# A change to a kernel

A Trainium2 kernel in raw Bass. Each change is traced through the code before it is run; then its result is given, and at the end why.

## The inputs

The reference program's inputs, by name, type and shape:

~~~text
x: float32 [2048, 256]
adj: float32 [2048, 2048]
L0_gnn_W1: float32 [256, 256]
L0_gnn_b1: float32 [256]
L0_gnn_W3: float32 [256, 256]
L0_gnn_b3: float32 [256]
L0_gnn_Wf: float32 [256, 256]
L0_gnn_bf: float32 [256]
L0_ffn_gate_w: float32 [256, 8]
L0_ffn_W1: float32 [8, 256, 1024]
L0_ffn_W2: float32 [8, 1024, 256]
L0_ffn_W3: float32 [8, 256, 1024]
~~~

## The kernel

This version passes the check below. Parts that the changes do not touch are left out, as marked.

~~~python
import concourse.bass as bass
from concourse import mybir
from concourse.alu_op_type import AluOpType as ALU
from contextlib import ExitStack
F32 = mybir.dt.float32
F32R = mybir.dt.float32r
BF16 = mybir.dt.bfloat16
I32 = mybir.dt.int32
U32 = mybir.dt.uint32
ACT = mybir.ActivationFunctionType
AX = mybir.AxisListType
def gnn_and_routed_ffn(nc, x, adj, W1, b1, W3, b3, Wf, bf, gate_w, EW1, EW2, EW3, out):
    P = nc.NUM_PARTITIONS
    N, D = x.shape
    E, _, H = EW1.shape
    KD = D // P
    KH = H // P
    NT = N // P
    CT = 4
    NC = NT // CT
    CW = CT * P
    TOPK = 2
    TILES = (TOPK * N + E * (P - 1)) // P
    EPS = 1e-5
    HW = 512
    RING = 3
    YR = 3
    TURN = 6
    assert TILES % YR == 0 and (TILES - 3) % TURN == 0 and NT * E == P and KD == 2
    table = nc.dram_tensor("ffn_in_rows", (N + P, D), F32).ap()
    ctx = ExitStack()
    with ctx:
        def sem(name):
            return ctx.enter_context(nc.semaphore(name))
        KB = 1024
        arena = ctx.enter_context(nc.sbuf_tensor("arena", [P, 202 * KB // 4], F32))
        base = 16512
        def at(name, shape, dtype, kb):
            return nc.alloc_sbuf_tensor_at(name, shape, dtype, offset=base + int(kb * KB))
        adj_s = at("adj_s", [P, NT, N], F32, 0)
        x_in = at("x_in", [P, NT, D], F32, 112)
        Z = at("Z", [P, 2, NT, D], F32R, 128)
# ... lines 43 to 63 left out
        EWS = 12 * H
# ... lines 65 to 72 left out
        def sb(name, shape, dt):
            return ctx.enter_context(nc.sbuf_tensor(name, shape, dt))
        ident = sb("ident", [P, P], F32)
        iota = sb("iota", [P, P], F32)
        tri = sb("tri", [P, P], BF16)
        ones_b = sb("ones_b", [P, P], BF16)
        bf_parts = sb("bf_parts", [2, D], F32R)
        one_rows = sb("one_rows", [2, P], F32R)
        gw = sb("gw", [P, KD, E], F32)
        bT = sb("bT", [P, 2, KD], F32)
        m_run = sb("m_run", [P, CT + 1, E], F32)
        pcol = sb("pcol", [P, 1], F32)
        idx = sb("idx", [P, TILES], I32)
        wt = sb("wt", [P, TILES], F32)
        idx_st = sb("idx_st", [P, YR, 1], I32)
        used = [0]
        def cut(*shape):
            n = 1
            for s in shape:
                n *= s
            v = route[:, used[0]:used[0] + n]
            used[0] += n
            if len(shape) == 1:
                return v
            names = " ".join("abcd"[:len(shape)])
            return v.rearrange(f"p ({names}) -> p {names}", **dict(zip("abcd", shape)))
        stats = sb("stats", [P, CT, 6], F32)
        mv = sb("mv", [P, CT, 2], F32)
        std = sb("std", [P, CT], F32)
        rstd = sb("rstd", [P, CT], F32)
        m8 = cut(CT, E)
        ix8 = cut(CT, E).bitcast(U32)
        oh = cut(2, CT, E)
        ohpos = cut(2, CT, E)
        idxf = cut(2, CT)
        dlt = cut(CT)
        ex = cut(CT)
        wk = cut(2, CT)
        gsl = cut(2 * CT).bitcast(I32)
        qi = cut(2 * CT).bitcast(I32)
        si = cut(2 * CT).bitcast(I32)
        qf = cut(2 * CT)
        sf = cut(2 * CT)
        posk = cut(2, CT)
        cnt = cut(E)
        cnt_i = cut(E).bitcast(I32)
        tl = cut(2, E)
        end = cut(E)
        sq = cut(2)
        vcol = sb("vcol", [P, NT], F32)
        eq_q = sb("eq_q", [P, E], F32)
        kq = sb("kq", [P, 1], F32)
        bf_sign = sb("bf_sign", [2, 1], F32)
        m_bf = sb("m_bf", [P, 3, CT * E], BF16)
        whi = sb("whi", [P, 2, 2 * CT], F32R)
        info = at("info", [P, 2, P], F32, 184)
        sel = at("sel", [P, P], F32, 185)
        tmp_j = at("tmp_j", [P, 8 * P], F32, 186)
        oh_q2 = at("oh_q2", [P, 2, P], F32R, 190)
        oh_s2 = at("oh_s2", [P, 2, 3 * P], F32R, 191)
        oh_m2 = at("oh_m2", [P, 2, P], F32, 194)
        te_i = sb("te_i", [1, TILES + 2], I32)
        te_f = sb("te_f", [1, 4, TILES + 1], F32)
        bank = [ctx.enter_context(nc.psum_tensor(f"bank{i}", [P, HW], F32)) for i in range(8)]
        acc = [[bank[0], bank[1]], [bank[2], bank[3]]]
        tp = [bank[4], bank[5]]
        sm = [bank[6], bank[7]]
        x_p = [bank[2], bank[3]]
        info_p = bank[5]
        gate_p = bank[4][:, 0:CT * E]
        pos_p = bank[4][:, CT * E:2 * CT * E]
        cnt_p = bank[0][:, 0:E]
        sel_p = bank[1][:, 0:TILES]
        wt_p = bank[2][:, 0:TILES]
        def token_bank(c, i):
            return (sm + acc[c % 2])[i]
        def oh_slot(c, n):
            m = 2 * CT * c + n
            four = c >= NC - 2
            used = m - 1 if not four or (c == NC - 2 and n < 2) else m - 3
            q, mask, s3 = (oh_q, oh_m, oh_s) if not four or n % 4 < 2 else (oh_q2, oh_m2, oh_s2)
            return q[:, n % 2, :], mask[:, n % 2, :], s3[:, n % 2, :], used
        up_p = bank[0:4]
        heT_p = bank[4:6]
        y_p = bank[6]
        xe_p = bank[7]
        s_const = sem("s_const")
        s_zero = sem("s_zero")
        s_x = [sem(f"s_x_in{g}") for g in range(NC)]
        s_w1 = sem("s_W1_in")
        s_w = sem("s_weights_in")
        s_adj = [sem("s_adj_even"), sem("s_adj_odd")]
        s_pool = sem("s_pool_own")
        s_alone = sem("s_alone")
        s_dve = sem("s_dve_own")
        s_sqrt = sem("s_sqrt")
        s_var = sem("s_var")
        s_xn = sem("s_xn")
        s_xtp = sem("s_xT_psum")
        s_xt = sem("s_xT")
        s_xtlo = sem("s_xT_lo")
        s_w1s = sem("s_W1_split")
        s_zp = sem("s_z_psum")
        s_zhi = sem("s_z_hi")
        s_zlo = sem("s_z_lo")
        s_tp = sem("s_adjT_psum")
        s_hi = sem("s_ring_hi")
        s_lo = sem("s_ring_lo")
        s_adjT = sem("s_adjT")
# ... lines 182 to 184 left out
        s_hlo = sem("s_hT_lo")
        s_w3s = sem("s_W3_split")
        s_z2p = sem("s_z2_psum")
        s_z2 = sem("s_z2")
        s_up = sem("s_u_psum")
        s_th = sem("s_tanh")
        s_xres = sem("s_x_res")
        s_x1 = sem("s_x1")
        s_xn1 = sem("s_xn1")
        s_x1st = sem("s_x1_stored")
        s_xn1st = sem("s_xn1_stored")
        s_gate = sem("s_gate_psum")
        s_bf = sem("s_bf_parts")
        s_dlt = sem("s_gap")
        s_idxf = sem("s_choices")
        s_exp = sem("s_exp")
        s_m = sem("s_chosen")
        s_pos = sem("s_pos_psum")
        s_oh = sem("s_onehots")
        s_mask = sem("s_slot_mask")
        s_ohw = sem("s_weighted_onehots")
        s_inf = sem("s_info_mm")
        s_qs = sem("s_slot_of_choice")
        s_te = sem("s_tile_experts")
        s_whi = sem("s_expert_w_hi")
        s_cnt = sem("s_counts_psum")
        s_sel = sem("s_select")
        s_selp = sem("s_slots_psum")
        s_slots = sem("s_slots")
        s_raw = [sem(f"s_raw{i}") for i in range(3)]
        s_ew = sem("s_expert_w")
        s_xg = [sem(f"s_xg{i}") for i in range(YR)]
        s_xs = sem("s_xs")
        s_xep = sem("s_xe_psum")
        s_xehi = sem("s_xe_hi")
        s_xelo = sem("s_xe_lo")
        s_ab = sem("s_up_psum")
        s_sil = sem("s_silu")
        s_he = sem("s_he")
        s_hep = sem("s_heT_psum")
        s_hehi = sem("s_heT_hi")
        s_helo = sem("s_heT_lo")
        s_yp = sem("s_y_psum")
        s_y = sem("s_y")
        s_sc = sem("s_y_added")
        SLOTS = [NT + (10 if c == NC - 2 else 2) for c in range(NC)]
        HOT = [[NT + k for k in ((10, 10, 11, 11, 12, 12, 13, 13) if c == NC - 2 else (3, 4, 6, 7, 9, 10, 12, 13))]
               for c in range(NC)]
        STEPS = HOT[-1][-1] + 2
        S1 = NC * NT
        block = ctx.enter_context(nc.Block())
        def static(v):
            return isinstance(v, int)
        def expert_load(sp, e, n):
            w = (EW1, EW3, EW2)[n]
            k = (KD, KD, KH)[n]
            one = w[bass.ds(e, 1), :, :].rearrange("o (k p) d -> p (o k) d", k=k)
            sp.dma_start(w_raw[:, n, :].rearrange("p (k d) -> p k d", k=k), one).then_inc(s_raw[n], 16)
        def ew_part(buf, n, lo):
            o = buf * EWS
            if n == 2:
                return ew[:, o + 8 * H + 2 * H * lo:o + 8 * H + 2 * H * (lo + 1)]
            v = ew[:, o + 4 * H * lo:o + 4 * H * (lo + 1)].rearrange("p (k d) -> p k d", k=KD)
            return v[:, :, n * H:(n + 1) * H]
        def raw_part(n):
            raw = w_raw[:, n, :]
            return raw if n == 2 else raw.rearrange("p (k d) -> p k d", k=KD)
        def plan_of(engine, j):
            v = engine.value_load(te_i[0:1, bass.ds(j, 1)], min_val=0, max_val=12 * E * E - 1)
            return v % E, v // E % E, v // (E * E) % 4, v // (4 * E * E)
        def refill(engine, plan, n, third):
            e, _, _, fill = plan
            for buf in range(2):
                with engine.If(fill == buf + 1):
                    third(e + 1, buf, n)
        @block.sync
        def _(sp):
            xv = x.rearrange("(t p) d -> p t d", p=P)
            adj_rows = adj.rearrange("(t p) n -> t p n", p=P)
            def x_load(g):
                sp.dma_start(x_in[:, CT * g:CT * (g + 1), :], xv[:, CT * g:CT * (g + 1), :]).then_inc(s_x[g], 16)
            def weight_load(i, w, done):
                sp.dma_start(Wg[:, i, :, :], w.rearrange("(k p) d -> p k d", p=P)).then_inc(done, 16)
            x_load(0)
            weight_load(0, W1, s_w1)
            for t in range(NT):
                if t >= 2:
                    sp.wait_ge(s_adj[t % 2], 16 * (t // 2))
                if CT <= t < CT + NC - 1:
                    x_load(t - CT + 1)
                if t == CT + NC:
                    weight_load(1, W3, s_w)
                    weight_load(2, Wf, s_w)
# ... lines 278 to 286 left out
            def residual(c):
                sp.dma_start(x_res[:, :, :], xv[:, CT * c:CT * (c + 1), :]).then_inc(s_xres, 16)
# ... lines 289 to 313 left out
        def _(pool):
            own = [0]
            def settle(ins):
                own[0] += 1
                ins.then_inc(s_pool, 1)
                pool.wait_ge(s_pool, own[0])
            settle(nc.gpsimd.memset(ident[:, :], 0.0))
            nc.gpsimd.affine_select(out=ident[:, :], in_=ident[:, :], compare_op=ALU.not_equal, fill=1.0, base=0,
                                    pattern=[[-1, P]], channel_multiplier=1).then_inc(s_const, 1)
            nc.gpsimd.memset(zero_rows[:, :], 0.0).then_inc(s_const, 1)
            settle(nc.gpsimd.memset(ones_b[:, :], 1.0))
            settle(nc.gpsimd.affine_select(out=tri[:, :], in_=ones_b[:, :], compare_op=ALU.is_gt, fill=0.0, base=0,
                                           pattern=[[1, P]], channel_multiplier=-1))
            nc.gpsimd.iota(iota[:, :], pattern=[[1, P]], base=0, channel_multiplier=0,
# ... lines 328 to 333 left out
            settle(nc.gpsimd.memset(eq_q[:, :], 1.0))
            settle(nc.gpsimd.affine_select(out=eq_q[:, :], in_=eq_q[:, :], compare_op=ALU.is_ge, fill=0.0, base=0,
                                           pattern=[[-NT, E]], channel_multiplier=1))
            settle(nc.gpsimd.affine_select(out=eq_q[:, :], in_=eq_q[:, :], compare_op=ALU.is_ge, fill=0.0,
                                           base=NT - 1, pattern=[[NT, E]], channel_multiplier=-1)
                   )
# ... lines 340 to 347 left out
            def split(e, n):
                pool.wait_ge(s_raw[n], 16 * (e + 1))
                nc.gpsimd.tensor_scalar(ew_part(e, n, 0), raw_part(n), 1.0, 0.0, ALU.mult, ALU.add).then_inc(s_whi, 1)
                pool.wait_ge(s_whi, 3 * e + n + 1)
                nc.gpsimd.tensor_tensor(ew_part(e, n, 1), raw_part(n), ew_part(e, n, 0).bitcast(F32),
                                        ALU.subtract).then_inc(s_ew, 1)
# ... lines 354 to 372 left out
            def wait_now(which, value):
                pool.wait_ge(which, value)
                pool.sem_inc(s_alone, 1)
            def add_rows(j, u):
                wait_now(s_y, j + 1)
                if not (static(j) and j == 0):
                    wait_now(s_sc, 16 * j)
                nc.gpsimd.indirect_dma_start(
                    out=out[:, :], out_offset=bass.IndirectOffsetOnAxis(ap=idx_st[:, u, :], axis=0),
                    in_=y_st[:, u, :], in_offset=None, bounds_check=N + P - 1,
                    compute_op=ALU.add).then_inc(s_sc, 16)
# ... lines 384 to 396 left out
        def _(act):
            def roots(n):
                act.wait_ge(s_var, n)
                nc.scalar.activation(std[:, :], mv[:, :, 1], ACT.Sqrt).then_inc(s_sqrt, 1)
            def x_T(t):
                act.wait_ge(s_xtp, t + 1)
                if t >= 2:
                    act.wait_ge(s_zp, t - 1)
                nc.scalar.copy(xTs[:, t % 2, 0, :, :], x_p[t % 2][:, 0:D].rearrange("p (k n) -> p k n", k=KD)
                               ).then_inc(s_xt, 1)
            def z1_hi(t):
                act.wait_ge(s_zp, t + 1)
                nc.scalar.copy(Z[:, 0, t, :], sm[t % 2][:, 0:D]).then_inc(s_zhi, 1)
            def hi_of_block(s):
# ... lines 411 to 415 left out
                if layer == 0:
# ... lines 417 to 419 left out
                    nc.scalar.copy(blk, src).then_inc(s_adjT, 1)
                else:
                    nc.scalar.copy(dst, blk).then_inc(s_hi, 1)
            def hidden1(c, f):
                act.wait_ge(s_mm, NT * (c + 1))
                if c == 0:
                    act.wait_ge(s_zero, 32)
                    act.wait_ge(s_bf, 1)
                else:
                    act.wait_ge(s_z2p, CT * c)
                for out_f in (hTs[:, 0, f, :], hTf[:, 1, f, :]):
                    last = nc.scalar.activation(out_f, acc[c % 2][f][:, :], ACT.Relu, bias=bT[:, 0, f:f + 1])
                last.then_inc(s_h1, 1)
            def hidden2(c):
                act.wait_ge(s_mm, S1 + NT * (c + 1))
                if c >= 2:
                    act.wait_ge(s_up, CT * (c - 1))
                else:
                    act.wait_ge(s_z2p, NT)
                for f in range(KD):
                    last = nc.scalar.activation(hT[:, c % 2, f, :], acc[c % 2][f][:, :], ACT.Relu,
                                                bias=bT[:, 1, f:f + 1])
                last.then_inc(s_h2, 1)
            def z_hi(t):
                act.wait_ge(s_z2, t + 1)
                act.wait_ge(s_mm, S1 - NT + t + 1)
                nc.scalar.copy(Z[:, 0, t, :], z2[:, t, :]).then_inc(s_zhi, 1)
            def token_work(c, k):
                if k in (3, 4):
                    for i in (2 * k - 6, 2 * k - 5):
                        act.wait_ge(s_up, CT * c + i + 1)
                        if c >= 1:
                            act.wait_ge(s_x1st, 16 * c)
                        nc.scalar.activation(x1[:, i, :], token_bank(c, i)[:, 0:D], ACT.Tanh).then_inc(s_th, 1)
                if k == 7:
                    roots(NC + c + 1)
                if k in (10, 11):
                    for i in (2 * k - 20, 2 * k - 19):
                        act.wait_ge(s_xtp, NT + CT * c + i + 1)
                        nc.scalar.copy(xT[:, i, :, :],
                                       token_bank(c, i)[:, 0:D].rearrange("p (k n) -> p k n", k=KD)).then_inc(s_xt, 1)
                if k == NT:
                    act.wait_ge(s_dlt, c + 1)
                    nc.scalar.activation(ex[:, :], dlt[:, :], ACT.Exp).then_inc(s_exp, 1)
                for n in range(2 * CT):
                    if k == HOT[c][n] + 1:
                        _, mask, s3, _ = oh_slot(c, n)
                        act.wait_ge(s_mask, 2 * CT * c + n + 1)
                        for a in range(2):
                            last = nc.scalar.activation(s3[:, (a + 1) * P:(a + 2) * P], mask, ACT.Copy, scale=whi[:, a, n:n + 1].bitcast(F32))
                        last.then_inc(s_ohw, 1)
            roots(1)
            x_T(0)
            x_T(1)
            z1_hi(0)
            for s in range(2 * S1):
                layer, c, jb = s // S1, s % S1 // NT, s % NT
                if s == S1:
                    act.wait_ge(s_adjT, S1)
                hi_of_block(s)
                if s < NT - CT and s % CT == 1:
                    roots(2 + s // CT)
                if s == CT:
                    act.wait_ge(s_const, 2)
                    for rows in (table, out):
                        act.dma_start(rows[N:N + P, :], zero_rows[:, :]).then_inc(s_zero, 16)
                if s < NT - 1:
                    if s < NT - 2:
                        x_T(s + 2)
                    z1_hi(s + 1)
                if NT <= s < S1 + NT and jb in (1, 2):
                    hidden1(s // NT - 1, jb - 1)
                if jb == 1 and s > S1 + NT:
                    hidden2(c - 1)
                if layer == 0 and c == NC - 1 and 2 <= jb < NT - CT + 2:
                    z_hi(jb - 2)
                if layer == 1 and c == 0 and 7 <= jb < 7 + CT:
                    z_hi(NT - CT + jb - 7)
                if layer == 1 and c >= 2:
                    token_work(c - 2, NT + jb)
                if layer == 1 and c >= 1:
                    token_work(c - 1, jb)
            hidden2(NC - 1)
            for k in range(NT):
                token_work(NC - 2, NT + k)
                token_work(NC - 1, k)
            for k in range(NT, STEPS):
                token_work(NC - 1, k)
            act.wait_ge(s_exp, NC)
            nc.scalar.activation(dlt[:, :], ex[:, :], ACT.Silu).then_inc(s_alone, 1)
            def xe_hi(j):
                act.wait_ge(s_xep, j + 1)
                if not (static(j) and j == 0):
                    act.wait_ge(s_ab, 2 * j)
                nc.scalar.copy(xeT[:, 0, :, :], xe_p[:, 0:D].rearrange("p (k n) -> p k n", k=KD)).then_inc(s_xehi, 1)
            def y_out(j, u):
                act.wait_ge(s_yp, j + 1)
                if not static(j) or j >= YR:
                    act.wait_ge(s_sc, 16 * (j - YR + 1))
                nc.scalar.copy(idx_st[:, u, :], idx[:, bass.ds(j, 1)])
                nc.scalar.activation(y_st[:, u, :], y_p[:, 0:D], ACT.Copy,
                                     scale=wt[:, bass.ds(j, 1)]).then_inc(s_y, 1)
            def third_hi(e, buf, n):
                act.wait_ge(s_raw[n], 16 * (e + 1))
                nc.scalar.copy(ew_part(buf, n, 0), raw_part(n)).then_inc(s_whi, 1)
            def tile(j, u, plan=None):
                for h in range(2):
                    if plan:
                        refill(nc.scalar, plan, h, third_hi)
                    act.wait_ge(s_ab, 2 * j + h + 1)
                    if not (static(j) and j == 0):
                        act.wait_ge(s_he, 2 * j + h - 1)
                    nc.scalar.activation(sil[:, h, :], up_p[h][:, :], ACT.Silu).then_inc(s_sil, 1)
                if not (static(j) and j == TILES - 1):
                    xe_hi(j + 1)
                if not (static(j) and j == 0):
                    y_out(j - 1, (u - 1) % YR)
                for h in range(2):
                    act.wait_ge(s_hep, 2 * j + h + 1)
                    nc.scalar.copy(heT[:, 0, CT * h:CT * (h + 1), :],
                                   heT_p[h][:, :].rearrange("p (k n) -> p k n", k=CT)).then_inc(s_hehi, 1)
            def guarded(j, u):
                plan = plan_of(nc.scalar, j)
                with nc.scalar.If(plan[2] == 1):
                    tile(j, u, plan)
                with nc.scalar.If(plan[2] == 2):
                    y_out(j - 1, (u - 1) % YR)
                refill(nc.scalar, plan, 2, third_hi)
            xe_hi(0)
            act.wait_ge(s_te, 1)
            tile(0, 0)
            act.wait_ge(s_ew, 6)
            for u in range(1, YR):
# ... lines 553 to 561 left out
        def _(dve):
            own = [0]
            def settle(ins):
                own[0] += 1
                ins.then_inc(s_dve, 1)
                dve.wait_ge(s_dve, own[0])
            def stats_of(src, tiles):
                for i in tiles:
                    last = nc.vector.bn_stats(stats[:, i, :], src(i))
                settle(last)
            def spread():
                for i in range(CT):
                    last = nc.vector.bn_aggr(mv[:, i, :], stats[:, i, :])
                settle(last)
                nc.vector.tensor_scalar(mv[:, :, 1], mv[:, :, 1], EPS, None, ALU.add).then_inc(s_var, 1)
            def roots(n):
                dve.wait_ge(s_sqrt, n)
                settle(nc.vector.reciprocal(rstd[:, :], std[:, :]))
# ... lines 580 to 592 left out
            def x_T_lo(t):
                dve.wait_ge(s_xt, t + 1)
                nc.vector.tensor_tensor(xTs[:, t % 2, 1, :, :], x_p[t % 2][:, 0:D].rearrange("p (k n) -> p k n", k=KD),
                                        xTs[:, t % 2, 0, :, :].bitcast(F32), ALU.subtract).then_inc(s_xtlo, 1)
            def z1_lo(t):
                dve.wait_ge(s_zhi, t + 1)
                nc.vector.tensor_tensor(Z[:, 1, t, :], sm[t % 2][:, 0:D], Z[:, 0, t, :].bitcast(F32),
                                        ALU.subtract).then_inc(s_zlo, 1)
            def lo_of_block(s):
                layer, c, jb = s // S1, s % S1 // NT, s % NT
                if layer == 0:
                    dve.wait_ge(s_adjT, s + 1)
                else:
                    dve.wait_ge(s_hi, s + 1)
                hi = ring[:, s % RING, 0, :].bitcast(F32).rearrange("p (i n) -> p i n", i=CT)
                lo = ring[:, s % RING, 1, :].rearrange("p (i n) -> p i n", i=CT)
                src = adj_s[:, CT * c:CT * (c + 1), jb * P:(jb + 1) * P]
                nc.vector.tensor_tensor(lo, src, hi, ALU.subtract).then_inc(s_lo, 1)
            def z_lo(t):
                dve.wait_ge(s_zhi, NT + t + 1)
                nc.vector.tensor_tensor(Z[:, 1, t, :], z2[:, t, :], Z[:, 0, t, :].bitcast(F32),
                                        ALU.subtract).then_inc(s_zlo, 1)
            def h_lo(c):
                dve.wait_ge(s_h1, KD * (c + 1))
                nc.vector.tensor_tensor(hTs[:, 1, :, :], hTf[:, 1, :, :], hTs[:, 0, :, :].bitcast(F32),
                                        ALU.subtract).then_inc(s_hlo, 1)
            def z2_out(t):
                dve.wait_ge(s_z2p, t + 1)
                nc.vector.tensor_copy(z2[:, t, :], sm[t % 2][:, 0:D]).then_inc(s_z2, 1)
            def bc(v, n):
                return v.unsqueeze(len(v.shape)).to_broadcast(list(v.shape) + [n])
            def mark(ins):
                own[0] += 1
                return ins.then_inc(s_dve, 1)
            def marked():
                dve.wait_ge(s_dve, own[0])
            def tile_counts(n):
                tq = tmp_j[:, 0:2 * E].rearrange("p (a e) -> p a e", a=2)
                if n == 0:
                    dve.wait_ge(s_cnt, 1)
# ... lines 633 to 663 left out
            def one_hot(c, n):
                m = 2 * CT * c + n
                t = CT * c + n % CT
                if n == 0:
                    dve.wait_ge(s_qs, c + 1)
                q, mask, s3, mapped = oh_slot(c, n)
                if c == NC - 2 and n in (2, 3):
                    dve.wait_ge(s_mm, 2 * S1)
                elif mapped > 0:
                    dve.wait_ge(s_inf, mapped)
                nc.vector.tensor_scalar(q, iota[:, :], qf[:, n:n + 1], None, ALU.is_equal)
                nc.vector.tensor_scalar(mask, iota[:, :], sf[:, n:n + 1], None, ALU.is_equal).then_inc(s_mask, 1)
                nc.vector.tensor_scalar(s3[:, 0:P], iota[:, :], sf[:, n:n + 1], vcol[:, t:t + 1],
                                        ALU.is_equal, ALU.mult).then_inc(s_oh, 1)
                if c == NC - 1:
                    tile_counts(n)
            def token_work(c, k):
# ... lines 681 to 696 left out
                                                ALU.subtract, ALU.mult).then_inc(s_xn1, 1)
                if k == NT - 2:
                    dve.wait_ge(s_gate, CT * (c + 1))
                    g = gate_p.rearrange("p (i e) -> p i e", e=E)
                    for i in range(CT):
                        last = nc.vector.max(out=m8[:, i, :], in_=g[:, i, :])
                    settle(last)
                    for i in range(CT):
                        last = nc.vector.max_index(out=ix8[:, i, :], in_max=m8[:, i, :], in_values=g[:, i, :])
                    settle(last)
                    nc.vector.tensor_tensor(dlt[:, :], m8[:, :, 1], m8[:, :, 0], ALU.subtract).then_inc(s_dlt, 1)
                    nc.vector.tensor_copy(idxf[:, :, :], ix8[:, :, 0:2].rearrange("p i k -> p k i")).then_inc(s_idxf, 1)
                if k == NT - 1:
                    dve.wait_ge(s_idxf, c + 1)
                    io = iota[:, 0:E].unsqueeze(1).to_broadcast([P, 2 * CT, E])
                    ohv = oh[:, :, :, :].rearrange("p k i e -> p (k i) e")
                    settle(nc.vector.tensor_tensor(ohv, io, bc(idxf.rearrange("p k i -> p (k i)"), E), ALU.is_equal))
                    if c >= 1:
                        settle(nc.vector.tensor_copy(m_run[:, 0, :], m_run[:, CT, :]))
                    mb = m_bf[:, 0, :].rearrange("p (i e) -> p i e", e=E)
                    settle(nc.vector.tensor_tensor(mb, oh[:, 0, :, :], oh[:, 1, :, :], ALU.add))
                    for i in range(CT):
                        settle(nc.vector.tensor_tensor(m_run[:, i + 1, :], m_run[:, i, :], mb[:, i, :], ALU.add))
                    nc.vector.tensor_copy(m_bf[:, 2, 0:E], m_run[:, CT, :])
                    nc.vector.tensor_copy(m_bf[:, 1, :].rearrange("p (i e) -> p i e", e=E),
                                          m_run[:, 0:CT, :]).then_inc(s_m, 1)
                if k == SLOTS[c]:
                    dve.wait_ge(s_pos, c + 1)
                    for k2 in range(2):
                        last = nc.vector.tensor_tensor(ohpos[:, k2, :, :], oh[:, k2, :, :],
                                                       pos_p.rearrange("p (i e) -> p i e", e=E), ALU.mult)
                    settle(last)
                    settle(nc.vector.tensor_reduce(posk[:, :, :], ohpos[:, :, :, :], AX.X, ALU.add))
                    dve.wait_ge(s_exp, c + 1)
                    nc.vector.tensor_scalar(wk[:, 1, :], ex[:, :], 1.0, None, ALU.add)
                    settle(nc.vector.scalar_tensor_tensor(
                        out=gsl[:, :], in0=idxf.rearrange("p k i -> p (k i)"), scalar=float(N),
                        in1=posk.rearrange("p k i -> p (k i)"), op0=ALU.mult, op1=ALU.add))
                    shift = P.bit_length() - 1
                    nc.vector.reciprocal(wk[:, 0, :], wk[:, 1, :])
                    nc.vector.tensor_scalar(qi[:, :], gsl[:, :], shift, None, ALU.logical_shift_right)
                    settle(nc.vector.tensor_scalar(si[:, :], gsl[:, :], P - 1, None, ALU.bitwise_and))
                    nc.vector.tensor_tensor(wk[:, 1, :], ex[:, :], wk[:, 0, :], ALU.mult)
                    nc.vector.tensor_copy(qf[:, :], qi[:, :])
                    settle(nc.vector.tensor_copy(sf[:, :], si[:, :]))
                    wkf = wk.rearrange("p k i -> p (k i)")
                    settle(nc.vector.tensor_copy(whi[:, 0, :], wkf))
                    nc.vector.tensor_tensor(whi[:, 1, :], wkf, whi[:, 0, :].bitcast(F32),
                                            ALU.subtract).then_inc(s_qs, 1)
                for n in range(2 * CT):
                    if k == HOT[c][n]:
                        one_hot(c, n)
            def split_bf():
                dve.wait_ge(s_w, 7 * 16)
                sign = bf_sign[:, :]
                nc.vector.tensor_scalar(one_rows[:, :], iota[0:2, :], 0.0, 1.0, ALU.mult, ALU.add)
                nc.vector.tensor_scalar(sign, pcol[0:2, :], -2.0, 1.0, ALU.mult, ALU.add)
                settle(nc.vector.tensor_copy(bf_hi[:, :], bf_in[:, :]))
                settle(nc.vector.tensor_scalar(bf_hi[:, :], bf_hi[:, :].bitcast(F32), sign, None, ALU.mult))
                nc.vector.scalar_tensor_tensor(out=bf_parts[:, :], in0=bf_in[:, :], scalar=pcol[0:2, :],
                                               in1=bf_hi[:, :].bitcast(F32), op0=ALU.mult, op1=ALU.add).then_inc(s_bf, 1)
            dve.wait_ge(s_const, 3)
            for part in range(3):
                x_norm(0, part)
                if part == 0:
                    dve.wait_ge(s_w1, 16)
                    settle(nc.vector.tensor_copy(W1s[:, 0, :, :], Wg[:, 0, :, :]))
                    nc.vector.tensor_tensor(W1s[:, 1, :, :], Wg[:, 0, :, :], W1s[:, 0, :, :].bitcast(F32),
                                            ALU.subtract).then_inc(s_w1s, 1)
            x_T_lo(0)
            x_T_lo(1)
            x_norm(1, 0)
            z1_lo(0)
            for s in range(2 * S1):
                layer, c, jb = s // S1, s % S1 // NT, s % NT
                if s == S1:
                    dve.wait_ge(s_adjT, S1)
                lo_of_block(s)
                if s < NT - CT - 1 and (s + 1) % CT < 3:
                    x_norm(1 + (s + 1) // CT, (s + 1) % CT)
                if s < NT - 2:
                    x_T_lo(s + 2)
                if s < NT - 1:
                    z1_lo(s + 1)
                if s == NT - 5:
                    dve.wait_ge(s_const, 4)
                    split_bf()
                if s == NT - 3:
                    settle(nc.vector.tensor_copy(W3s[:, 0, :, :], Wg[:, 1, :, :]))
                    nc.vector.tensor_tensor(W3s[:, 1, :, :], Wg[:, 1, :, :], W3s[:, 0, :, :].bitcast(F32),
                                            ALU.subtract).then_inc(s_w3s, 1)
                if NT <= s < S1 + NT:
                    before = s // NT - 1
                    if jb == 3:
                        h_lo(before)
                    if jb in (5, 6):
                        z2_out(CT * before + 2 * jb - 10)
                        z2_out(CT * before + 2 * jb - 9)
                if layer == 0 and c == NC - 1 and 2 <= jb < NT - CT + 2:
                    z_lo(jb - 2)
                if layer == 1 and c == 0 and 7 <= jb < 7 + CT:
                    z_lo(NT - CT + jb - 7)
                if layer == 1 and c >= 2:
                    token_work(c - 2, NT + jb)
                if layer == 1 and c >= 1:
                    token_work(c - 1, jb)
            for k in range(NT):
                token_work(NC - 2, NT + k)
                token_work(NC - 1, k)
            for k in range(NT, STEPS):
                token_work(NC - 1, k)
            dve.wait_ge(s_inf, 2 * NT)
            nc.vector.tensor_copy(info[:, 0, :], info_p[:, 0:P]).then_inc(s_sel, 1)
            settle(nc.vector.tensor_copy(info[:, 1, :], info_p[:, P:2 * P]))
            nc.vector.tensor_tensor(info[:, 1, :], info[:, 1, :], info_p[:, 2 * P:3 * P], ALU.add).then_inc(s_sel, 1)
            dve.wait_ge(s_selp, 1)
            pad = tmp_j[:, 640:640 + TILES]
            settle(nc.vector.tensor_scalar(pad, sel_p, 0.0, pcol[:, :], ALU.is_equal, ALU.mult))
            nc.vector.scalar_tensor_tensor(out=idx[:, :], in0=pad, scalar=float(N), in1=sel_p,
                                           op0=ALU.add, op1=ALU.subtract).then_inc(s_slots, 1)
            dve.wait_ge(s_selp, 2)
            nc.vector.tensor_copy(wt[:, :], wt_p)
            TU = TILES + 1
            cmp = tmp_j[0:1, 16:16 + TU * (E - 1)].rearrange("p (j e) -> p j e", e=E - 1)
            te, use, fill, wk_t = (te_f[:, a, :] for a in range(4))
            ej = end[0:1, 0:E - 1].unsqueeze(1).to_broadcast([1, TU, E - 1])
            settle(nc.vector.tensor_tensor(cmp, ej, bc(iota[0:1, 0:TU], E - 1), ALU.is_le))
            nc.vector.tensor_scalar(use, iota[0:1, 0:TU], end[0:1, E - 1:E], None, ALU.is_lt)
            nc.vector.tensor_scalar(wk_t, iota[0:1, 0:TU], end[0:1, E - 1:E], 2.0, ALU.is_equal, ALU.mult)
            settle(nc.vector.tensor_reduce(te, cmp, AX.X, ALU.add))
            nc.vector.tensor_tensor(use, use, wk_t, ALU.add)
            nc.vector.memset(fill[:, 0:1], 0.0)
            settle(nc.vector.tensor_scalar(te_i[:, 0:TU], te, 1.0, None, ALU.add))
            nc.vector.tensor_tensor(fill[:, 1:TU], te[:, 1:TU], te[:, 0:TU - 1], ALU.subtract)
            nc.vector.tensor_scalar(wk_t, te, float(E - 2), None, ALU.is_le)
            settle(nc.vector.tensor_scalar(te_i[:, 0:TU], te_i[:, 0:TU], 1, None, ALU.bitwise_and))
            settle(nc.vector.tensor_tensor(fill, fill, wk_t, ALU.mult))
            settle(nc.vector.tensor_copy(wk_t, te_i[:, 0:TU]))
            settle(nc.vector.scalar_tensor_tensor(out=fill, in0=wk_t, scalar=1.0, in1=fill,
                                                  op0=ALU.add, op1=ALU.mult))
            settle(nc.vector.scalar_tensor_tensor(out=fill, in0=fill, scalar=4.0, in1=use,
                                                  op0=ALU.mult, op1=ALU.add))
            settle(nc.vector.tensor_scalar(fill, fill, float(E), None, ALU.mult))
            settle(nc.vector.tensor_tensor(fill[:, 1:TU], fill[:, 1:TU], te[:, 0:TU - 1], ALU.add))
            settle(nc.vector.scalar_tensor_tensor(out=te_i[:, 0:TU], in0=fill, scalar=float(E), in1=te,
                                                  op0=ALU.mult, op1=ALU.add))
            nc.vector.tensor_copy(te_i[:, TU:TU + 1], end[0:1, E - 1:E]).then_inc(s_te, 1)
            def row_copy(j, u, i):
                dve.wait_ge(s_xg[u], 16 * (i + 1))
                if not (static(j) and j == 0):
                    dve.wait_ge(s_xep, j)
                nc.vector.tensor_copy(xs[:, :], xg[:, bass.ds(j, 1), :].rearrange("p o d -> p (o d)")).then_inc(s_xs, 1)
            def xe_lo(j):
                dve.wait_ge(s_xehi, j + 1)
                nc.vector.tensor_tensor(xeT[:, 1, :, :], xe_p[:, 0:D].rearrange("p (k n) -> p k n", k=KD),
                                        xeT[:, 0, :, :].bitcast(F32), ALU.subtract).then_inc(s_xelo, 1)
            def third_lo(e, buf, n):
                dve.wait_ge(s_whi, 3 * e + n + 1)
                nc.vector.tensor_tensor(ew_part(buf, n, 1), raw_part(n), ew_part(buf, n, 0).bitcast(F32),
                                        ALU.subtract).then_inc(s_ew, 1)
            def tile(j, u, i, plan=None):
                if not (static(j) and j == TILES - 1):
                    row_copy(j + 1, (u + 1) % YR, i + (u + 1) // YR)
                if plan:
                    refill(nc.vector, plan, 0, third_lo)
                for h in range(2):
                    dve.wait_ge(s_sil, 2 * j + h + 1)
                    if not (static(j) and j == 0):
                        dve.wait_ge(s_hep, 2 * j)
                    nc.vector.tensor_tensor(he[:, h * HW:(h + 1) * HW], sil[:, h, :], up_p[2 + h][:, :],
                                            ALU.mult).then_inc(s_he, 1)
# ... lines 868 to 877 left out
            def guarded(j, u, i):
                plan = plan_of(nc.vector, j)
                with nc.vector.If(plan[2] == 1):
                    tile(j, u, i, plan)
                refill(nc.vector, plan, 2, third_lo)
# ... lines 883 to 897 left out
        def _(pe):
            pe.wait_ge(s_const, 3)
            pe.wait_ge(s_w1, 16)
            def x_T(t):
                pe.wait_ge(s_xn, t // CT + 1)
                if t >= 2:
                    pe.wait_ge(s_xtlo, t - 1)
                for k in range(KD):
                    last = nc.tensor.transpose(x_p[t % 2][:, k * P:(k + 1) * P], x_in[:, t, k * P:(k + 1) * P],
                                               ident[:, :])
                last.then_inc(s_xtp, 1)
            def z1_rows(t):
                pe.wait_ge(s_w1s, 1)
                pe.wait_ge(s_xtlo, t + 1)
                if t >= 2:
                    pe.wait_ge(s_zlo, t - 1)
                for k in range(KD):
                    for xl, wl in ((0, 0), (0, 1), (1, 0)):
                        last = nc.tensor.matmul(sm[t % 2][:, 0:D], xTs[:, t % 2, xl, k, :], W1s[:, wl, k, :],
                                                start=(k == xl == wl == 0), stop=(k == KD - 1 and xl == 1))
                last.then_inc(s_zp, 1)
            def transpose_block(s):
                c, jb = s // NT, s % NT
                if jb == 0:
                    for par in range(2):
                        pe.wait_ge(s_adj[par], 16 * (CT * (c + 1) // 2))
                if s >= 2:
                    pe.wait_ge(s_adjT, s - 1)
                for i in range(CT):
                    last = nc.tensor.transpose(tp[s % 2][:, i * P:(i + 1) * P],
                                               adj_s[:, CT * c + i, jb * P:(jb + 1) * P], ident[:, :])
                last.then_inc(s_tp, 1)
            def product(s):
# ... lines 931 to 936 left out
                if jb == 0 and n >= 2:
                    if n - 2 < NC:
                        pe.wait_ge(s_h1, KD * (n - 1))
                    else:
                        pe.wait_ge(s_h2, n - 1 - NC)
                    if n >= NC + 2:
# ... lines 943 to 952 left out
            def z2_rows(t):
                c = t // CT
                pe.wait_ge(s_w3s, 1)
                pe.wait_ge(s_hlo, c + 1)
                if t >= 2:
                    pe.wait_ge(s_z2, t - 1)
                for k in range(KD):
                    for hl, wl in ((0, 0), (0, 1), (1, 0)):
                        last = nc.tensor.matmul(sm[t % 2][:, 0:D], hTs[:, hl, k, (t % CT) * P:(t % CT + 1) * P],
                                                W3s[:, wl, k, :], start=(k == hl == wl == 0),
                                                stop=(k == KD - 1 and hl == 1))
                last.then_inc(s_z2p, 1)
            def slot_map(c, n):
                m = 2 * CT * c + n
                pe.wait_ge(s_oh, m + 1)
                pe.wait_ge(s_ohw, m + 1)
                q, _, s3, _ = oh_slot(c, n)
                nc.tensor.matmul(info_p[:, 0:3 * P], q, s3, start=(m == 0),
                                 stop=(m == 2 * NT - 1)).then_inc(s_inf, 1)
            def token_work(c, k):
                if k in (2, 3):
                    for i in (2 * k - 4, 2 * k - 3):
                        b = token_bank(c, i)[:, 0:D]
                        pe.wait_ge(s_h2, c + 1)
                        if c == 0:
                            pe.wait_ge(s_z2, NT)
                            pe.wait_ge(s_bf, 1)
                        nc.tensor.matmul(b, one_rows[:, :], bf_parts[:, :], start=True, stop=False)
                        for f in range(KD):
                            last = nc.tensor.matmul(b, hT[:, c % 2, f, i * P:(i + 1) * P], Wg[:, 2, f, :],
                                                    start=False, stop=(f == KD - 1))
                        last.then_inc(s_up, 1)
                if k in (9, 10):
                    for i in (2 * k - 18, 2 * k - 17):
                        pe.wait_ge(s_xn1, CT * c + i + 1)
                        for f in range(KD):
                            last = nc.tensor.transpose(token_bank(c, i)[:, f * P:(f + 1) * P],
                                                       xn1[:, i, f * P:(f + 1) * P], ident[:, :])
                        last.then_inc(s_xtp, 1)
                if k in (11, 12):
                    for i in (2 * k - 22, 2 * k - 21):
                        pe.wait_ge(s_xt, NT + CT * c + i + 1)
                        if c >= 1:
                            pe.wait_ge(s_qs, c)
                        for f in range(KD):
                            last = nc.tensor.matmul(gate_p[:, i * E:(i + 1) * E], xT[:, i, f, :], gw[:, f, :],
                                                    start=(f == 0), stop=(f == KD - 1))
                        last.then_inc(s_gate, 1)
                if k == NT:
                    pe.wait_ge(s_m, c + 1)
                    nc.tensor.matmul(pos_p, tri[:, :], m_bf[:, 0, :], start=True, stop=False)
                    nc.tensor.matmul(pos_p, ones_b[:, :], m_bf[:, 1, :], start=False, stop=True).then_inc(s_pos, 1)
                for n in range(2 * CT):
                    if k == HOT[c][n] + 1:
                        slot_map(c, n)
            for t in range(2):
                x_T(t)
            z1_rows(0)
            transpose_block(0)
            transpose_block(1)
            for s in range(2 * S1):
                layer, c, jb = s // S1, s % S1 // NT, s % NT
                if s == NT:
                    pe.wait_ge(s_w, 7 * 16)
                if s < NT - 1:
                    if s < NT - 2:
                        x_T(s + 2)
                    z1_rows(s + 1)
                if s + 2 < S1:
                    transpose_block(s + 2)
                product(s)
                if NT <= s < S1 + NT and jb in (4, 5):
                    z2_rows(CT * (s // NT - 1) + 2 * jb - 8)
                    z2_rows(CT * (s // NT - 1) + 2 * jb - 7)
                if layer == 1 and c >= 2:
                    token_work(c - 2, NT + jb)
                if layer == 1 and c >= 1:
                    token_work(c - 1, jb)
            for k in range(NT):
                token_work(NC - 2, NT + k)
                token_work(NC - 1, k)
            token_work(NC - 1, NT)
            nc.tensor.matmul(cnt_p, ones_b[:, :], m_bf[:, 2, 0:E], start=True, stop=True).then_inc(s_cnt, 1)
            for k in range(NT + 1, STEPS):
                token_work(NC - 1, k)
            for a, b in enumerate((sel_p, wt_p)):
                pe.wait_ge(s_sel, a + 1)
                nc.tensor.matmul(b, info[:, a, :], sel[:, 0:TILES], start=True, stop=True).then_inc(s_selp, 1)
            def rows_T(j):
                pe.wait_ge(s_xs, j + 1)
                if not (static(j) and j == 0):
                    pe.wait_ge(s_xelo, j)
                for k in range(KD):
                    last = nc.tensor.transpose(xe_p[:, k * P:(k + 1) * P], xs[:, k * P:(k + 1) * P], ident[:, :])
                last.then_inc(s_xep, 1)
            def three(out_ap, k0, k1, stat, w_at):
                for k in range(k0, k1):
                    for sl, wl in ((0, 0), (0, 1), (1, 0)):
                        last = nc.tensor.matmul(out_ap, stat[:, sl, k, :], w_at(k, wl),
                                                start=(k == k0 and sl == wl == 0), stop=(k == k1 - 1 and sl == 1))
                return last
            def up_from(j, buf):
                for h in range(2):
                    if not (static(j) and j == 0):
                        pe.wait_ge(s_he, 2 * j - 1 + h)
                    for m in range(2):
                        o = buf * EWS + m * H + h * HW
                        last = three(up_p[2 * m + h][:, :], 0, KD, xeT,
                                     lambda k, lo: ew[:, o + 4 * H * lo + 2 * H * k:][:, 0:HW])
                    last.then_inc(s_ab, 1)
            def down_from(buf):
                o = buf * EWS + 8 * H
                three(y_p[:, 0:D], 0, KH, heT, lambda k, lo: ew[:, o + 2 * H * lo + D * k:][:, 0:D]).then_inc(s_yp, 1)
            def up(j, e):
                pe.wait_ge(s_ew, 3 * e + 2)
                pe.wait_ge(s_xelo, j + 1)
                side = e % 2
                for buf in range(2):
                    with nc.tensor.If(side == buf):
                        up_from(j, buf)
            def down(j, e):
                pe.wait_ge(s_ew, 3 * e + 3)
                pe.wait_ge(s_helo, 2 * j + 2)
                if not (static(j) and j == 0):
                    pe.wait_ge(s_y, j)
                if static(e):
                    down_from(e % 2)
                    return
                side = e % 2
                for buf in range(2):
                    with nc.tensor.If(side == buf):
                        down_from(buf)
            def hidden_T(j):
                for h in range(2):
                    pe.wait_ge(s_he, 2 * j + h + 1)
                    for k in range(CT):
                        last = nc.tensor.transpose(heT_p[h][:, k * P:(k + 1) * P],
                                                   he[:, (CT * h + k) * P:(CT * h + k + 1) * P], ident[:, :])
                    last.then_inc(s_hep, 1)
            def outputs_before(j, plan):
                with nc.tensor.If(plan[2] > 0):
                    down(j - 1, plan[1])
            def middle(j, plan, last=False):
                outputs_before(j, plan)
                following = plan_of(nc.tensor, j + 1)
                with nc.tensor.If(plan[2] == 1):
                    hidden_T(j)
                with nc.tensor.If(following[2] == 1):
                    up(j + 1, following[0])
                    if last:
                        pe.wait_ge(s_xelo, TILES)
                    else:
                        rows_T(j + 2)
                return following
# ... lines 1107 to 1126 left out
_INS = ['x', 'adj', 'L0_gnn_W1', 'L0_gnn_b1', 'L0_gnn_W3', 'L0_gnn_b3', 'L0_gnn_Wf', 'L0_gnn_bf', 'L0_ffn_gate_w',
        'L0_ffn_W1', 'L0_ffn_W2', 'L0_ffn_W3']
def kernel(**inputs):
# ... lines 1130 to 1134 left out
    for name in _INS:
        a = np.ascontiguousarray(inputs[name])
        arrays[f"in_{name}"] = a
        args.append(nc.dram_tensor(f"in_{name}", a.shape, mybir.dt.from_np(a.dtype), kind="ExternalInput").ap())
    n, d = inputs['x'].shape
    o = nc.dram_tensor("out_0", (n + nc.NUM_PARTITIONS, d), F32, kind="ExternalOutput").ap()
# ... lines 1141 to 1144 left out
~~~

## The check

Each version is built for the chip and then run in the instruction-level simulator with its race detector on. The run must end, and the outputs must be finite and agree with the reference within bounds. A version can fail by a data race, a semaphore race, a deadlock, NaN or inf, wrong values, a read of memory that it has not written, or a refusal by the build. The simulator fills memory that was never written with NaN and refuses most reads of bytes that still belong to an earlier tile.

## Change 1, to the kernel above

~~~diff
--- before.py
+++ after.py
@@ -228,7 +228,7 @@
         s_y = sem("s_y")
         s_sc = sem("s_y_added")
         SLOTS = [NT + (10 if c == NC - 2 else 2) for c in range(NC)]
-        HOT = [[NT + k for k in ((10, 10, 11, 11, 12, 12, 13, 13) if c == NC - 2 else (3, 4, 6, 7, 9, 10, 12, 13))]
+        HOT = [[NT + k for k in ((12, 12, 12, 12, 16, 16, 16, 16) if c == NC - 2 else (3, 4, 6, 7, 9, 10, 12, 13))]
                for c in range(NC)]
         STEPS = HOT[-1][-1] + 2
         S1 = NC * NT
@@ -500,10 +500,8 @@
                 if layer == 1 and c >= 1:
                     token_work(c - 1, jb)
             hidden2(NC - 1)
-            for k in range(NT):
+            for k in range(STEPS):
                 token_work(NC - 2, NT + k)
-                token_work(NC - 1, k)
-            for k in range(NT, STEPS):
                 token_work(NC - 1, k)
             act.wait_ge(s_exp, NC)
             nc.scalar.activation(dlt[:, :], ex[:, :], ACT.Silu).then_inc(s_alone, 1)
@@ -800,10 +798,8 @@
                     token_work(c - 2, NT + jb)
                 if layer == 1 and c >= 1:
                     token_work(c - 1, jb)
-            for k in range(NT):
+            for k in range(STEPS):
                 token_work(NC - 2, NT + k)
-                token_work(NC - 1, k)
-            for k in range(NT, STEPS):
                 token_work(NC - 1, k)
             dve.wait_ge(s_inf, 2 * NT)
             nc.vector.tensor_copy(info[:, 0, :], info_p[:, 0:P]).then_inc(s_sel, 1)
@@ -1028,12 +1024,12 @@
                     token_work(c - 2, NT + jb)
                 if layer == 1 and c >= 1:
                     token_work(c - 1, jb)
-            for k in range(NT):
+            for k in range(NT + 1):
                 token_work(NC - 2, NT + k)
                 token_work(NC - 1, k)
-            token_work(NC - 1, NT)
             nc.tensor.matmul(cnt_p, ones_b[:, :], m_bf[:, 2, 0:E], start=True, stop=True).then_inc(s_cnt, 1)
             for k in range(NT + 1, STEPS):
+                token_work(NC - 2, NT + k)
                 token_work(NC - 1, k)
             for a, b in enumerate((sel_p, wt_p)):
                 pe.wait_ge(s_sel, a + 1)
~~~

### Trace

1. Diff, in order.
 - `HOT`: for `c == NC - 2` the offsets become (12,12,12,12,16,16,16,16). This moves `one_hot`, the ACT masked copies and `slot_map` of that chunk. They touch `oh_q/oh_m/oh_s`, the second set, `whi`, `qf`, `sf`, `info_p`, `s_mask`, `s_oh`, `s_ohw`, `s_inf`.
 - ACT tail: one loop over `range(STEPS)` now calls both chunks, so `token_work(NC - 2, NT + k)` runs past k = NT - 1.
 - DVE tail: the same.
 - PE tail: the first loop runs to k = NT and covers the former lone `token_work(NC - 1, NT)`. After the `cnt_p` matmul the second loop also calls chunk NC-2.

2. Numbers. The asserts `NT * E == P` and `KD == 2` give D = 256. `CT * E` and the `range(NT)` schedule fit NT = 16, E = 8, NC = 4, N = 2048. TILES = (4096 + 1016)//128 = 39, which meets 39 % 3 == 0 and 36 % 6 == 0. SLOTS = [18, 18, 26, 18]. HOT[2] = 28 four times, then 32 four times. HOT[3] = 19, 20, 22, 23, 25, 26, 28, 29. STEPS = 29 + 2 = 31, unchanged.

3. Are all steps of chunk 2 reached? The tail calls `token_work(2, 16 + k)` for k = 0..30, so up to 46. HOT 28 comes at k = 12 and 32 at k = 16. The ACT copies and `slot_map` come at 29 (k = 13) and 33 (k = 17). On PE, k = 17 is the first trip of the second loop, which now includes chunk 2. All eight maps are issued, and m runs 16..23 before 24..31, so `stop=(m == 2 * NT - 1)` and the counts of `s_oh`, `s_ohw`, `s_inf` keep their order.

4. One-hot buffer reuse. For (2,0), m = 16 and `used` = 15; (2,1) needs 16. Both are chunk 1 maps issued at its steps 29 and 30, inside the main loop. (2,2) and (2,3) wait `s_mm >= 2 * S1`, and all products precede the tail on PE. (2,4) needs `s_inf` 17, (2,5) 18, (2,6) 19, (2,7) 20: exactly the maps of n = 0..3, which PE issues at k = 13. (3,0) has m = 24 and `used` = 21, the map of (2,4), which read the same slot 0 of the first set. Each reuse is covered by `dve.wait_ge(s_inf, mapped)`.

5. Is there a cycle? PE at k = 13 needs `s_oh` and `s_ohw` up to 20, made by DVE at k = 12 and ACT at k = 13. DVE at k = 16 needs `s_inf` 20, available after PE k = 13. PE at k = 17 needs DVE k = 16 and ACT k = 17. ACT k = 17 needs `s_mask` 24, from DVE k = 16. DVE k = 18 needs `s_pos` 4, from PE k = 16. `tile_counts(0)` at DVE k = 19 visibly waits `s_cnt`, issued by PE after k = 16. Every dependency points to an earlier step, so no deadlock arises in the printed lines.

6. `qf` and `sf`: DVE reads them in `one_hot(2, 4..7)` at k = 16 and rewrites them in `token_work(3, 18)` at k = 18. Reader and writer are the same in-order engine, with several `settle` waits in between. That pair is ordered.

7. `whi`: it has a single copy, `sb("whi", [P, 2, 2 * CT], F32R)`. DVE writes it at k == SLOTS[c]. ACT reads it in `nc.scalar.activation(s3[...], mask, ACT.Copy, scale=whi[:, a, n:n + 1].bitcast(F32))` at HOT + 1. The chunk 2 reads for n = 4..7 now stand at ACT k = 17. The chunk 3 write `settle(nc.vector.tensor_copy(whi[:, 0, :], wkf))` stands at DVE k = 18, in `token_work(3, 18)`. Loop position means nothing across engines: the Trainium skill, in its architecture overview, says each engine has its own instruction stream and they synchronise only through semaphores. Which wait holds the DVE write behind the ACT reads?

8. Candidate `dve.wait_ge(s_pos, c + 1)`, value 4. The fourth increment comes from PE `token_work(3, 16)` at k = 16. Before it, PE has passed `slot_map(2, 0..3)`, whose waits reach `s_ohw` 20. The maps of n = 4..7, waiting for 21..24, are issued at k = 17, after the `s_pos` matmul. This wait therefore proves only the ACT copies up to n = 3.
 Under the former offsets the last chunk 2 map was at step 30, k = 14, before the chunk 3 position matmul. `s_pos` 4 then implied `s_ohw` 24 and closed the reuse. The same chain holds for chunk 0 to 1 and for chunk 1 to 2, whose maps all end at step 30, before the later chunk's step 16.

9. Candidate `dve.wait_ge(s_exp, c + 1)`, value 4. ACT issues that Exp in `token_work(3, 16)` at k = 16, one trip before the reads of `token_work(2, 33)` at k = 17. The increment precedes the reads in ACT's queue and says nothing of their completion.

10. Other DVE waits between k = 16 and the write. `one_hot(2, 7)` waits `s_inf` 20, again only n = 3. `one_hot(3, 0)`, waiting `s_inf` 21, is at k = 19, after the write. The `settle` waits use `s_dve`, DVE's own counter. Part of DVE `token_work` is left out; its place is ahead of the k == NT - 2 branch, and no printed line there adds a wait on `s_ohw` at k = 17 or 18.

11. The schedule is reachable: DVE raises `s_mask` to 24 at k = 16, and with `s_pos` and `s_exp` already at 4 it runs straight through the small chunk 3 operations. ACT has eight copies over 128 columns to do for n = 4..7. The DVE write of `whi[:, 0, :]` covers columns 4..7 that ACT is to read, then `whi[:, 1, :]` follows the same way. An early write would give chunk 2 tokens chunk 3 weights. Nothing orders the pair on any schedule.

12. Remaining places. `ex` and `dlt`: chunk 2 reads `ex` at DVE k = 10, and the chunk 3 Exp waits `s_dlt` 4 from DVE k = 14. `pos_p` of chunk 2 is read at k = 10; chunk 3's gate matmuls wait `s_qs` 3, so bank 4 is protected. `info_p` accumulates in bank 5 through PE only and is read after `s_inf` 32. `cnt_p` in bank 0 keeps its place after the chunk 3 position matmul. These all close.

13. Forecast: the buffers, counts and PSUM banks stay covered, but moving the last four chunk 2 maps behind the chunk 3 position matmul removes the implied ordering on `whi`. ACT's read and DVE's overwrite are unordered, and the race detector should report this before any wrong value is compared.

Verdict before the run: it fails with a data race (chance of passing: 5 in 100).

### Result

The version failed with a data race.

~~~text
RaceCondition: Single-core race (core 0)
WRITE(whi) without proper synchronization with prior op READ(whi) which is Activation instruction #351, but this WRITE is only synchronized with Activation instructions through #350.
Prior Instruction I-1299 : ACT Activation wait:S[s_slot_mask]>=21 out=[dt.float32r@oh_s_59_set+128:[[768, 128], [1, 128]]] in=[dt.float32@oh_m_69_set:[[256, 128], [1, 128]], 0, dt.float32@whi_set+4:[[16, 128], [1, 1]], 0] func=ActivationFunctionType.Copy 
Current Instruction I-2974 : DVE TensorCopy wait:S[s_dve_own]>=102 out=[dt.float32r@whi_set:[[16, 128], [1, 8]]] in=[dt.float32@route_70_set+208:[[512, 128], [1, 8]]]  update:S[s_dve_own]++1
~~~

## Trying a fix

Steps 7 to 11 found this fault. The prior READ I-1299, waiting `s_slot_mask` >= 21, is ACT's `n = 4` masked copy of chunk 2 at `whi+4`, Activation #351. The WRITE I-2974 is chunk 3's `whi[:, 0, :]` copy, covered through #350 only. A DVE wait on `s_ohw` for `2 * CT * c` is missing.

~~~diff
--- before.py
+++ after.py
@@ -739,4 +739,6 @@
                     settle(nc.vector.tensor_copy(sf[:, :], si[:, :]))
                     wkf = wk.rearrange("p k i -> p (k i)")
+                    if c >= 1:
+                        dve.wait_ge(s_ohw, 2 * CT * c)
                     settle(nc.vector.tensor_copy(whi[:, 0, :], wkf))
                     nc.vector.tensor_tensor(whi[:, 1, :], wkf, whi[:, 0, :].bitcast(F32),
~~~

For chunk 3 the wait asks for 24, which the ACT copies of `n = 7` reach at k = 17, after both reads of every column. They need `s_mask` 24 from DVE k = 16, before the wait at k = 18, so no cycle forms. Chunks 1 and 2 ask for 8 and 16, long since due. The later `whi[:, 1, :]` write is covered too. The remaining risk is a second reuse in left-out lines. Chance of passing: 91 in 100.

The patched version passed the check.

The pass confirms that `s_ohw` 24 holds the chunk 3 write behind all eight chunk 2 column reads, and that the moved maps end without deadlock. It was not run on a chip. The patch cures the fault: `whi` stays single, and DVE gives up running ahead of ACT's last chunk 2 copies at that write. The waits for 8 and 16 add no order that chunks 1 and 2 lacked, so the run does not show they are needed.

## Why change 1 failed

The rule comes from the Trainium skill's architecture overview: engines are ordered only by semaphores, so an overwrite needs a wait that implies the other engine's earlier read.

Before the change, PE's issue order supplied it: each chunk's last map stood ahead of the next chunk's position matmul. A chip could be harmed (not run): DVE may overwrite weights before ACT reads them, giving chunk 2 chunk 3's weights.

The trace in hindsight. The forecast was right, by the right cause. Steps 7 to 9 decided it, and they hold.

Step 10 leaned on left-out DVE lines, and step 5 on partly left-out `tile_counts`. The result settles step 10's doubt: no hidden wait covers the `n = 4` read. It does not by itself settle step 5, although the patched version keeps the same schedule, with one more DVE wait, and passes, so no deadlock arises there. Step 5's closing words, that every dependency points to an earlier step, are too strong: PE at k = 13 and k = 17 waits for ACT copies of the same k. No cycle forms, because those copies wait for DVE work of an earlier step and not for those maps.

To carry over. When consumers on one engine are moved later across a software-pipelined loop, list each operand they read whose storage is written again, whether it has one copy or several. Check that the next writer's waits still imply those reads, including orderings that held only through a third engine's issue order.
